# A change to a kernel

A Trainium2 kernel in raw Bass. Each change is traced through the code before it is run; then its result is given, and at the end why.

## The inputs

From the reference program:

~~~python
kernel_name = 'mk_hybrid_d1_jaxref_r8_cb97f6'
~~~

The reference program's inputs, by name, type and shape:

~~~text
L0_attn_a_x: float32 [8, 512, 128]
L0_attn_a_wq: float32 [128, 128]
L0_attn_a_bq: float32 [128]
L0_attn_a_wk: float32 [128, 128]
L0_attn_a_bk: float32 [128]
L0_attn_a_wv: float32 [128, 128]
L0_attn_a_bv: float32 [128]
L0_attn_a_wp: float32 [128, 128]
L0_attn_a_bp: float32 [128]
L0_attn_b_W_attn: float32 [128, 384]
L0_attn_b_b_attn: float32 [384]
L0_attn_b_W_proj: float32 [128, 128]
L0_attn_b_b_proj: float32 [128]
L0_ffn_Wq: float32 [128, 512]
L0_ffn_Wk: float32 [128, 512]
L0_ffn_Ws: float32 [128, 40]
L0_ffn_Wd: float32 [128, 40]
L0_ffn_Wv: float32 [5, 128, 64]
L0_ffn_Wo: float32 [5, 64, 128]
~~~

## The kernel

This version passes the check below. Parts that the changes do not touch are left out, as marked.

~~~python
import numpy as np
import concourse.bass as bass
from concourse import mybir
from contextlib import ExitStack
def attention_and_mixture(nc, x, wa, wp, ba, bv, bp, tab, wqk, wgv, wo, ident_in, mask_in, out):
    F32, F32R, BF = mybir.dt.float32, mybir.dt.float32r, mybir.dt.bfloat16
    ALU, ACT, AX = mybir.AluOpType, mybir.ActivationFunctionType, mybir.AxisListType
    B, T, C = x.shape
    P = 128
    NT = T // P
    ROUNDS = wa.shape[0]
    UNITS = ROUNDS * B
    LAST = UNITS + 3
    EPS = 1e-5
    HA, DA = 16, C // 16
    GA = 4
    SA = HA // GA
    SCALE_A = float(1.0 / np.sqrt(np.float32(DA)))
    SPLITS_Q = (0, 1, 0, 1, 2, 0)
    SPLITS_K = (0, 0, 1, 1, 0, 2)
    NSP = len(SPLITS_Q)
    ROWS_P1 = 96
    ROWS_P2 = ROWS_P1 + 2
    HF, DF, E = 8, 64, wo.shape[0] // 64
# ... lines 25 to 27 left out
    PAIRS = HF // 2
    NG = 2 * HF * E
    NX = E * DF
    ZCH = [(0, 128), (128, 256), (256, NX)]
# ... lines 32 to 43 left out
    with ctx:
# ... lines 45 to 48 left out
        class Signal:
            def __init__(self, name, per, unit=1, times=UNITS):
                self.sem = ctx.enter_context(nc.semaphore(name))
                self.per, self.unit, self.times = per, unit, times
                self.first = per * unit
            def at(self, j, n, lag=0):
                value = j * self.first + ((1 - lag) * self.per + n) * self.unit
                return min(max(value, 0), (self.times + 1) * self.first)
# ... lines 57 to 65 left out
        xl = sb("xl", [P, NT, C])
        xr = sb("xr", [P, NT, C])
        xn = sb("xn", [P, NT, C])
        xnT = sb("xnT", [C, T])
# ... lines 70 to 74 left out
        parts = sb("parts", [P, 2, 3, T], BF)
        Qs = sb("Qs", [ROWS_P2, HA, T], BF)
        Ks = sb("Ks", [ROWS_P2, HA, T], BF)
        Vs = sb("Vs", [P, NT, HA, DA + 1])
# ... lines 79 to 87 left out
        wqk_s = sb("wqk_s", [P, 2 * HF * DF])
        wgv_s = sb("wgv_s", [P, NG + NX])
        wo_s = sb("wo_s", [P, 3, C])
        Qf = sb("Qf", [P, PAIRS, T])
        Kf = sb("Kf", [P, PAIRS, T])
        Pq = sb("Pq", [P, 2, GF * NT, T])
        gate = sb("gate", [P, E, NT, 2 * HF])
        xv = sb("xv", [P, NT, NX])
# ... lines 96 to 112 left out
        ZT = parts[:, :, :, :].rearrange("p q c t -> p (q c t)").bitcast(F32).rearrange("p (c t) -> p c t", c=3)
        S1 = [pb("S1a"), pb("S1b"), pb("S1c")]
# ... lines 115 to 117 left out
        M0_USES = ["rows1",
                   "rows2", "ZT1", "F out",
                   "rows3", "A xnT", "A qp",
                   "A kp",
                   "A yNT", "F xnT", "F gate1", "F gate3", "F k0", "F k1",
                   "rows0", "F k2", "F k3"]
        M1_USES = ["YT6",
# ... lines 125 to 129 left out
                   "YT4", "F gate0", "F gate2", "F q0", "F q1",
                   "YT5", "F q2", "F q3"]
        N_BANKS = [NA_B] * SA + [NF_B] * SF
        NS = SA + SF
        STEPS = NA_B
        F_STEPS = [(6, 8), (6, 9), (7, 6), (7, 8)]
        V_STEPS = [(s, b) for s, bs in ((1, (8, 9)), (2, (1, 3, 5, 8)), (3, (0, 2, 4, 7)), (4, (0, 1, 3, 4, 5, 6, 7)),
                                        (5, (0, 1, 2)))
                   for b in bs]
        N1 = sum(N_BANKS)
        AHEAD = 2
        BEFORE2 = [sum(N_BANKS[:s]) for s in range(NS)]
        BEFORE1 = [sum(N_BANKS[i % NS] for i in range(AHEAD, AHEAD + s)) for s in range(NS)]
        m0_filled = Signal("m0_filled", len(M0_USES), times=LAST)
        m0_drained = Signal("m0_drained", len(M0_USES), times=LAST)
        m1_filled = Signal("m1_filled", len(M1_USES), times=LAST)
        m1_drained = Signal("m1_drained", len(M1_USES), times=LAST)
        s1_filled = Signal("s1_filled", N1, times=LAST)
        s1_read = Signal("s1_read", SA * NA_B, times=LAST)
        s2_filled = Signal("s2_filled", N1, times=LAST)
# ... lines 150 to 160 stand in the diff
        resA_stored = Signal("resA_stored", 1, 16)
        resF_stored = Signal("resF_stored", 1, 16)
        wa_loaded = Signal("wa_loaded", 4, 16)
        scattered = Signal("scattered", 2 * NSP, 16)
        rowsA_in = Signal("rowsA_in", 2 * SA, 16)
        maxF_ready = Signal("maxF_ready", SF * NF_B)
        expF_done = Signal("expF_done", SF * NF_B)
        resA_ready = Signal("resA_ready", 1)
        resF_ready = Signal("resF_ready", 1)
        varA_ready = Signal("varA_ready", 1)
        varF_ready = Signal("varF_ready", 1)
        rstdA_ready = Signal("rstdA_ready", 1)
        rstdF_ready = Signal("rstdF_ready", 1)
        xnA_ready = Signal("xnA_ready", 1)
        xnF_ready = Signal("xnF_ready", 1)
        rot_ready = Signal("rot_ready", 2)
        part0_ready = Signal("part0_ready", 2)
        rest1_ready = Signal("rest1_ready", 2)
        part1_ready = Signal("part1_ready", 2)
        part2_ready = Signal("part2_ready", 2)
# ... lines 181 to 200 left out
        def place(k, use):
            uses = M0_USES if use in M0_USES else M1_USES
            if k == UNITS + 1:
                late = [u for u in uses if u in ("ZT0", "ZT1", "ZT2", "F out")]
# ... lines 205 to 216 left out
            return signal.sem, signal.at(k, place(k, use))
        def steps_of_output(k):
            return ((3, 9), (4, 1)) if k == UNITS + 1 else ((1, 9), (2, 1))
        def s1_free(k, n):
            if n <= 0:
                return (s1_read.sem, s1_read.at(k, n, 0))
            slot = max(i for i in range(NS) if BEFORE1[i] < n)
            group, b = (slot + AHEAD) % NS, n - BEFORE1[slot]
            if group >= SA:
                return expF_done.sem, expF_done.at(k, (group - SA) * NF_B + b, 2)
            done = sum(N_BANKS[(i + AHEAD) % NS] for i in range(slot) if (i + AHEAD) % NS < SA) + b
            return s1_read.sem, s1_read.at(k, done)
        def parts_of(j):
            return dict(a=0 <= j - 1 < UNITS, f=0 <= j - 2 < UNITS, f_end=0 <= j - 3 < UNITS, a_prep=0 <= j < UNITS,
                        f_prep=0 <= j - 1 < UNITS)
        block = ctx.enter_context(nc.Block())
        @block.sync
        def _(sp):
# ... lines 235 to 252 stand in the diff
                    for i in range(2):
                        sp.dma_start(Qs[ROWS_P1 + i:ROWS_P1 + i + 1, GA * group:GA * group + GA, :],
                                     mrowA[i * GA * NT:(i + 1) * GA * NT, :]).then_inc(rowsA_in.sem, 16)
                if f_end:
                    sp.wait_ge(resA_ready.sem, resA_ready.at(j, 1, 2))
                    sp.dma_start(xr[:, :, :], stream(j - 3)).then_inc(xrF_loaded.sem, 16)
                if a:
                    rows(1)
# ... lines 261 to 271 stand in the diff
                    sp.wait_ge(resF_ready.sem, resF_ready.at(j, 1, 3))
                    sp.dma_start(stream(j - 3), res[:, :, :]).then_inc(resF_stored.sem, 16)
# ... lines 274 to 286 stand in the diff
                                         parts[:, qk, order[r], :]).then_inc(scattered.sem, 16)
                if a:
                    sp.wait_ge(resA_ready.sem, resA_ready.at(j, 1, 1))
                    sp.dma_start(stream(j - 1), res[:, :, :]).then_inc(resA_stored.sem, 16)
                if a_prep:
                    rows(0)
            for j in range(LAST):
                iteration(j, **parts_of(j))
            sp.wait_ge(resF_stored.sem, resF_stored.at(UNITS - 1, 1))
        @block.tensor
        def _(pe):
            for s in (m0_filled, m1_filled, s1_filled, s2_filled, y_filled):
                pe.sem_inc(s.sem, s.first)
            pe.wait_ge(consts_loaded.sem, 16 * NSET)
            pe.wait_ge(dve_init.sem, dve_init.per)
            pe.wait_ge(consts_cast.sem, consts_cast.per)
            def iteration(j, a, f, f_end, a_prep, f_prep):
                def skip(use):
                    pe.wait_ge(*free_for(j, use))
                    pe.sem_inc(is_full(use), 1)
                    pe.sem_inc(is_free(use), 1)
                def pass1(slot, b):
                    group, n = (slot + AHEAD) % NS, BEFORE1[slot] + b + 1
                    t = S1[(n - 1) % len(S1)]
                    if group >= SA and b % GF:
                        return
                    if not (a if slot < 2 else f if slot < 6 else a_prep):
                        if b == 0:
                            pe.wait_ge(*s1_free(j, n - 1))
                            pe.sem_inc(s1_filled.sem, N_BANKS[group])
                            if group < SA:
                                pe.sem_inc(s1_read.sem, N_BANKS[group])
                        return
                    if group == 0 and b == 0:
                        pe.wait_ge(scattered.sem, scattered.at(j, 2 * NSP))
# ... lines 322 to 328 stand in the diff
                            nc.tensor.matmul(t[:, col:col + keys], Qs[0:ROWS_P1, hh, qt * P:keys],
                                             Ks[0:ROWS_P1, hh, 0:keys], start=True, stop=False)
                            last = nc.tensor.matmul(t[:, col + qt * P:col + keys], identb[:, :], maskb[:, :],
                                                    start=False, stop=True)
                        last.then_inc(s1_filled.sem, 1)
                    else:
# ... lines 335 to 340 stand in the diff
                    n = BEFORE2[slot] + b + 1
                    t = S2[(n - 1) % len(S2)]
                    if not (a if slot < SA else f):
                        if b == 0:
                            pe.wait_ge(exps_done.sem, exps_done.at(j, n - 1))
# ... lines 346 to 351 stand in the diff
                    if slot < SA:
                        for h, kt, col in BANKS_A2[b]:
                            hh = GA * slot + h
                            last = nc.tensor.matmul(t[:, col:col + T - kt * P], Ks[0:ROWS_P2, hh, kt * P:kt * P + P],
                                                    Qs[0:ROWS_P2, hh, kt * P:T], start=True, stop=True)
                    else:
                        pe.wait_ge(expF_done.sem, expF_done.at(j, NF_B * (slot - SA) + b + 1, 2))
                        for kt in range(NT):
                            last = nc.tensor.transpose(t[:, kt * P:kt * P + P], Pq[:, slot % 2, b, kt * P:kt * P + P],
                                                       ident[:, :])
                    last.then_inc(s2_filled.sem, 1)
                def has_values(slot):
                    return f_end if slot == 0 else a if slot <= SA else f
                def values(slot, kt):
                    group = (slot - 1) % NS
                    if not has_values(slot):
                        if kt == 0:
                            pe.wait_ge(y_copied.sem, y_copied.at(j, slot))
                            pe.sem_inc(y_filled.sem, 1)
# ... lines 371 to 374 left out
                    if group < SA:
# ... lines 376 to 380 left out
                        for h in range(GA):
                            b, col = next((b, c) for b in range(NA_B) for hh, t, c in BANKS_A2[b] if (hh, t) == (h, kt))
                            last = nc.tensor.matmul(Y[32 * h:32 * h + DA + 1, kt * P:T], Vs[:, kt, GA * group + h, :],
                                                    PT[:, group % 2, b, col:col + T - kt * P],
                                                    start=(kt == 0), stop=(kt == NT - 1), tile_position=(0, 32 * h))
                    else:
                        if kt == 0:
                            pe.wait_ge(exps_done.sem, exps_done.at(j, BEFORE2[slot]))
# ... lines 389 to 396 left out
                def rows(group):
                    use = f"rows{group}"
                    if not (a_prep if group == 0 else a):
# ... lines 400 to 406 left out
                def value_transposes(slot):
                    use = f"YT{(slot - 2) % NS}"
                    if not (f_end if slot < 2 else a if slot < 2 + SA else f):
                        return skip(use)
                    pe.wait_ge(y_copied.sem, y_copied.at(j, slot))
                    pe.wait_ge(*free_for(j, use))
                    t = bank(use)
                    for i in range(NT):
                        last = nc.tensor.transpose(t[:, i * P:(i + 1) * P], ySB[:, i * P:(i + 1) * P], ident[:, :])
                    last.then_inc(is_full(use), 1)
                def xn_transposes(use, has):
                    if not has:
                        return skip(use)
                    if use == "A xnT":
                        pe.wait_ge(xnA_ready.sem, xnA_ready.at(j, 1))
                    else:
                        pe.wait_ge(xnF_ready.sem, xnF_ready.at(j, 1, 1))
                    pe.wait_ge(*free_for(j, use))
                    t = bank(use)
                    for i in range(NT):
                        last = nc.tensor.transpose(t[:, i * P:(i + 1) * P], xn[:, i, :], ident[:, :])
                    last.then_inc(is_full(use), 1)
                def a_project(use):
                    if not a_prep:
                        return skip(use)
                    if use == "A q":
                        pe.wait_ge(wa_loaded.sem, wa_loaded.at(j, 4))
                        pe.wait_ge(*drained(j, "A xnT"))
# ... lines 435 to 437 left out
                    nc.tensor.matmul(t[:, :], wa_s[:, w, :], xnT[:, :], start=True, stop=True).then_inc(is_full(use), 1)
                def a_project_values():
                    if not a_prep:
# ... lines 441 to 443 left out
                    for i in range(NT):
                        last = nc.tensor.matmul(t[:, i * C:(i + 1) * C], xnT[:, i * P:(i + 1) * P], wa_s[:, 4, :],
# ... lines 446 to 456 left out
                def a_output():
                    if not a:
                        return skip("A out")
                    pe.wait_ge(xrA_loaded.sem, xrA_loaded.at(j, 3, 1))
                    pe.wait_ge(*drained(j, "A yNT"))
                    pe.wait_ge(*free_for(j, "A out"))
                    t = bank("A out")
                    for i in range(NT):
                        last = nc.tensor.matmul(t[:, i * C:(i + 1) * C], yT[:, i * P:(i + 1) * P], wp_s[:, :],
                                                start=True, stop=True)
                    last.then_inc(is_full("A out"), 1)
                def f_project(p):
                    for i, use in enumerate((f"F q{p}", f"F k{p}")):
                        if not f_prep:
                            skip(use)
                            continue
                        pe.wait_ge(*free_for(j, use))
                        t = bank(use)
                        w0 = i * HF * DF + p * P
                        nc.tensor.matmul(t[:, :], wqk_s[:, w0:w0 + P], xnT[:, :], start=True,
                                         stop=True).then_inc(is_full(use), 1)
                def f_gates(i):
                    use = f"F gate{i}"
                    if not f_prep:
# ... lines 481 to 486 stand in the diff
                                     start=True, stop=True).then_inc(is_full(use), 1)
                def z_transposes(c):
                    use = f"ZT{c}"
                    if not f_end:
                        return skip(use)
                    if c == 0:
                        pe.wait_ge(z_acc.sem, z_acc.at(j, HF - 1, 3))
                    lo, hi = ZCH[c]
                    pe.wait_ge(*free_for(j, use))
                    t = bank(use)
                    for i in range(NT):
                        zi = Z[:, i, :, :].rearrange("p e d -> p (e d)")
                        last = nc.tensor.transpose(t[0:hi - lo, i * P:(i + 1) * P], zi[:, lo:hi], ident[:, :])
                    last.then_inc(is_full(use), 1)
                def f_output():
                    if not f_end:
                        return skip("F out")
                    pe.wait_ge(*drained(j, "ZT2"))
                    pe.wait_ge(*drained(j, "ZT1"))
                    pe.wait_ge(*free_for(j, "F out"))
                    t = bank("F out")
                    for i in range(NT):
                        for c, (lo, hi) in enumerate(ZCH):
                            last = nc.tensor.matmul(t[:, i * C:(i + 1) * C], ZT[0:hi - lo, c, i * P:(i + 1) * P],
                                                    wo_s[0:hi - lo, c, :], start=(c == 0), stop=(c == 2))
# ... lines 512 to 517 stand in the diff
                        if b < N_BANKS[slot]:
                            pass2(slot, b)
# ... lines 520 to 526 stand in the diff
                        if at == (2, 6):
                            a_project("A q")
                        if at == (2, 7):
                            a_project("A qp")
                        if at == (3, 4):
                            a_project("A k")
                            a_project("A kp")
                        if at == (5, 3):
                            a_project_values()
                        if at == (5, 2):
# ... lines 537 to 553 stand in the diff
                            z_transposes(1)
                            z_transposes(2)
                        if at == out_step:
                            f_output()
            for j in range(LAST):
                iteration(j, **parts_of(j))
        @block.scalar
        def _(act):
            for s in (exps_done, expF_done, y_copied, part0_ready, part1_ready, sig_e):
                act.sem_inc(s.sem, s.first)
            act.wait_ge(consts_loaded.sem, 16 * NSET)
            nc.scalar.activation(identb[:, :], ident[:, :], ACT.Copy).then_inc(consts_cast.sem, 1)
            nc.scalar.activation(maskb[:, :], maskf, ACT.Copy).then_inc(consts_cast.sem, 1)
            def iteration(j, a, f, f_end, a_prep, f_prep):
                def drain(use, dst, src):
                    act.wait_ge(*filled(j, use))
                    nc.scalar.activation(dst, src, ACT.Copy).then_inc(is_free(use), 1)
                def exps(slot, b):
                    n = BEFORE2[slot] + b + 1
                    if b == 0:
                        act.wait_ge(y_filled.sem, y_filled.at(j, slot))
                    act.wait_ge(s2_filled.sem, s2_filled.at(j, n))
# ... lines 576 to 584 left out
                def exps_f(slot, b):
# ... lines 586 to 590 left out
                    nc.scalar.activation(Pq[:, g % 2, b, :], S1[(n - 1) % len(S1)][:, :], ACT.Exp,
                                         bias=nmaxF[:, GF * g + h, qt:qt + 1],
                                         accum_out=denF[:, qt, GF * g + h:GF * g + h + 1]).then_inc(expF_done.sem, 1)
                def rows(group):
                    if not (a_prep if group == 0 else a):
                        return
                    act.wait_ge(rowsA_in.sem, rowsA_in.at(j, 2 * group, 1 if group else 0))
                    drain(f"rows{group}", mrowA[:, :], bank(f"rows{group}")[:, :].bitcast(BF)[0:2 * GA * NT, 0:P])
                def part0(qk):
                    act.wait_ge(rot_ready.sem, rot_ready.at(j, qk + 1))
                    if qk == 0:
                        act.wait_ge(scattered.sem, scattered.at(j, 0))
                    nc.scalar.activation(parts[:, qk, 0, :], rot, ACT.Copy).then_inc(part0_ready.sem, 1)
                def part1(qk):
                    act.wait_ge(rest1_ready.sem, rest1_ready.at(j, qk + 1))
                    nc.scalar.activation(parts[:, qk, 1, :], rot2, ACT.Copy).then_inc(part1_ready.sem, 1)
                def f_copies(p):
                    act.wait_ge(expF_done.sem, expF_done.at(j, NF_B * (p + 1), 2))
                    act.wait_ge(*filled(j, f"F q{p}"))
                    nc.scalar.activation(Qf[:, p, :], bank(f"F q{p}")[:, :], ACT.Copy,
                                         scale=SCALE_F).then_inc(is_free(f"F q{p}"), 1)
                    drain(f"F k{p}", Kf[:, p, :], bank(f"F k{p}")[:, :])
                def f_gates(i):
                    use = f"F gate{i}"
                    if i == 0:
                        act.wait_ge(v_mult.sem, v_mult.at(j, v_mult.per, 2))
                    act.wait_ge(*filled(j, use))
                    nc.scalar.activation(gate[:, :, i, :], bank(use)[:, 0:NG].rearrange("p (e g) -> p e g", e=E), ACT.Copy)
                    nc.scalar.activation(xv[:, i, :], bank(use)[:, NG:NG + NX], ACT.Copy).then_inc(is_free(use), 1)
                z_step, out_step = steps_of_output(j)
                for slot in range(NS):
                    for b in range(STEPS):
                        if 2 <= slot < 6 and 1 <= b <= NF_B and f:
                            exps_f(slot, b - 1)
                        if b < N_BANKS[slot] and (a if slot < SA else f):
                            exps(slot, b)
                        at = (slot, b)
                        if b == 8 and (f_end if slot == 0 else a if slot <= SA else f):
                            act.wait_ge(y_filled.sem, y_filled.at(j, slot + 1))
                            nc.scalar.activation(ySB[:, :], Y[:, :], ACT.Copy).then_inc(y_copied.sem, 1)
                        if at == (5, 2) and a:
                            drain("A yNT", yT[:, :], bank("A yNT")[:, :])
                        if b == 3 and (slot + 1) % NS < SA:
                            rows((slot + 1) % NS)
                        if at == (2, 5) and a_prep:
                            act.wait_ge(*filled(j, "A v", 1))
                            act.wait_ge(*filled(j, "F k3", 1))
                            drain("A xnT", xnT[:, :], bank("A xnT")[:, :])
                        if at in ((2, 9), (3, 9)) and a_prep:
# ... lines 640 to 645 stand in the diff
                        if at in F_STEPS and f_prep:
                            f_copies(F_STEPS.index(at))
                        if at == (6, 5) and f_prep:
                            f_gates(0)
                            f_gates(1)
                        if at == (6, 6) and f_prep:
                            f_gates(2)
                            f_gates(3)
                        if at == z_step and f_end:
                            for c in range(3):
                                lo, hi = ZCH[c]
                                if c == 0:
                                    act.wait_ge(scattered.sem, scattered.at(j, 0))
                                drain(f"ZT{c}", ZT[0:hi - lo, c, :], bank(f"ZT{c}")[0:hi - lo, :])
                        if at == (6, 7) and f_prep:
                            act.wait_ge(*drained(j, "F gate2"))
                            act.wait_ge(*drained(j, "F gate3"))
                            nc.scalar.activation(wv_s[:, :, :, :].rearrange("p e t h -> p (e t) h"),
                                                 gate[:, :, :, 0:HF].rearrange("p e t h -> p (e t) h"),
                                                 ACT.Exp, scale=-1.0).then_inc(sig_e.sem, 1)
            for j in range(LAST):
                iteration(j, **parts_of(j))
        @block.vector
        def _(dve):
            for s in (m0_drained, m1_drained, s1_read, maxF_ready, resA_ready, resF_ready, varA_ready, varF_ready, xnA_ready,
# ... lines 671 to 683 stand in the diff
                    for i in range(NT):
                        last = nc.vector.bn_stats(stats[:, i, :], src[:, i, :])
                    last.then_inc(chain.sem, 1)
                    dve.wait_ge(chain.sem, chain.at(j, 1, lag))
                    for i in range(NT):
                        last = nc.vector.bn_aggr(mv[:, i, :], stats[:, i, :])
                    last.then_inc(chain.sem, 1)
                    dve.wait_ge(chain.sem, chain.at(j, 2, lag))
                    nc.vector.tensor_scalar(var_eps[:, :], mv[:, :, 1], EPS, None, ALU.add).then_inc(var_ready.sem, 1)
                def normalise(src, rstd_ready, xn_ready, lag):
                    dve.wait_ge(rstd_ready.sem, rstd_ready.at(j, 1, lag))
                    for i in range(NT):
                        last = nc.vector.tensor_scalar(xn[:, i, :], src[:, i, :], mv[:, i, 0:1], rstd[:, i:i + 1],
                                                       ALU.subtract, ALU.mult)
                    last.then_inc(xn_ready.sem, 1)
                def rotate(qk, half):
                    use = (("A q", "A qp"), ("A k", "A kp"))[qk][half]
                    if qk == 0 and half == 0:
                        dve.wait_ge(wa_loaded.sem, wa_loaded.at(j, 4))
                    if qk and half == 0:
                        dve.wait_ge(part2_ready.sem, part2_ready.at(j, 1))
                    dve.wait_ge(*filled(j, use))
                    nc.vector.scalar_tensor_tensor((rot, rot2)[half], bank(use)[:, :],
                                                   ba_s[:, 2 * qk + half:2 * qk + half + 1], tab_s[:, half, :],
                                                   ALU.add, ALU.mult).then_inc(is_free(use), 1)
                    if half:
                        for use in (("A q", "A qp"), ("A k", "A kp"))[qk]:
                            dve.wait_ge(*drained(j, use))
                        nc.vector.tensor_tensor(rot, rot, rot2, ALU.add).then_inc(rot_ready.sem, 1)
                def a_values():
                    dve.wait_ge(y_filled.sem, y_filled.at(j, SA + 1))
                    dve.wait_ge(*filled(j, "A v"))
                    nc.vector.tensor_tensor(
                        Vs[:, :, :, 0:DA], bank("A v")[:, :].rearrange("p (t h d) -> p t h d", t=NT, h=HA),
                        bv_s[:, :].rearrange("p (h d) -> p h d", h=HA).unsqueeze(1).broadcast_to([P, NT, HA, DA]),
                        ALU.add).then_inc(is_free("A v"), 1)
                def maxima(slot, b):
                    group, n = (slot + AHEAD) % NS, BEFORE1[slot] + b + 1
                    dve.wait_ge(s1_filled.sem, s1_filled.at(j, n))
                    t = S1[(n - 1) % len(S1)]
# ... lines 724 to 739 left out
                def split_maxima(group, lag):
# ... lines 741 to 746 left out
                    dve.wait_ge(*filled(j, f"rows{before}", 1 if group == 1 else 0))
# ... lines 748 to 751 left out
                def a_norm(g):
                    dve.wait_ge(*filled(j, f"YT{g}"))
                    v = bank(f"YT{g}")[:, :].rearrange("p (t h r) -> p t h r", t=NT, h=GA)
                    nc.vector.reciprocal(recA[:, :, :], v[:, :, :, DA]).then_inc(normA_chain.sem, 1)
                    dve.wait_ge(normA_chain.sem, normA_chain.at(j, g + 1, 1))
                    nc.vector.tensor_tensor(
                        yN[:, :, GA * DA * g:GA * DA * (g + 1)].rearrange("p t (h d) -> p t h d", h=GA), v[:, :, :, 0:DA],
                        recA[:, :, :].unsqueeze(3).broadcast_to([P, NT, GA, DA]),
# ... lines 760 to 767 left out
                def f_compare(e):
                    if e == 0:
                        dve.wait_ge(*drained(j, "F gate2"))
                        dve.wait_ge(*drained(j, "F gate3"))
# ... lines 772 to 815 left out
                def f_mix_weights():
                    dve.wait_ge(expF_done.sem, expF_done.at(j, expF_done.per, 2))
# ... lines 818 to 824 left out
                def f_mix(g, h, lag):
# ... lines 826 to 831 left out
                    if hh == 1:
                        dve.wait_ge(v_acc.sem, v_acc.at(j, v_acc.per, lag))
                    if hh > 2:
                        dve.wait_ge(z_acc.sem, z_acc.at(j, hh - 2, lag))
                    nc.vector.tensor_tensor(ztmp[:, hh % 2, :, :, :] if hh else Z[:, :, :, :],
                                            y[:, :, h:h + 1, :].broadcast_to([P, NT, E, DF]),
                                            wz[:, :, :, hh].rearrange("p e t -> p t e").unsqueeze(3).broadcast_to([P, NT, E, DF]),
                                            ALU.mult).then_inc(z_mult.sem, 1)
                    if h == GF - 1:
                        dve.wait_ge(z_mult.sem, z_mult.at(j, GF * g + GF, lag))
                        dve.sem_inc(is_free(f"YT{SA + g}"), 1)
                def f_output():
                    dve.wait_ge(xrF_loaded.sem, xrF_loaded.at(j, 1, 3))
                    dve.wait_ge(resA_stored.sem, resA_stored.at(j, 1, 2))
                    dve.wait_ge(*filled(j, "F out"))
                    nc.vector.tensor_tensor(res[:, :, :].rearrange("p t c -> p (t c)"), bank("F out")[:, :],
                                            xr[:, :, :].rearrange("p t c -> p (t c)"), ALU.add).then_inc(resF_ready.sem, 1)
                    dve.wait_ge(resF_ready.sem, resF_ready.at(j, 1, 3))
                    dve.sem_inc(is_free("F out"), 1)
                z_step, out_step = steps_of_output(j)
                for slot in range(NS):
# ... lines 853 to 858 stand in the diff
                        at = (slot, b)
                        if b in (1, 3) and slot in (0, 1, 6, 7) and (f if slot > 1 else f_end):
                            if (slot, b) == (6, 1):
                                f_mix_weights()
                            f_mix((slot - 2) % NS - SA, b // 2, 3 if slot < 2 else 2)
                        if at == (1, 6) and a_prep:
                            dve.wait_ge(xlA_loaded.sem, xlA_loaded.at(j, 1))
                            variances(xl, lnA_chain, varA_ready, 0)
                        if at in ((2, 6), (2, 7), (3, 5), (3, 6)) and a_prep:
                            rotate(*divmod(((2, 6), (2, 7), (3, 5), (3, 6)).index(at), 2))
                        if at == (1, 9) and a_prep:
                            normalise(xl, rstdA_ready, xnA_ready, 0)
                        if at == (5, 9) and f_prep:
                            normalise(res, rstdF_ready, xnF_ready, 1)
                        if at == (5, 3) and a_prep:
                            a_values()
                        if at == (5, 5) and a:
                            a_output()
                        if at in ((6, 7), (6, 8)) and f_prep:
                            for e in ((0, 1), (2, 3, 4))[b - 7]:
                                f_compare(e)
                        if at in ((6, 9), (7, 0)) and f_prep:
                            f_count(slot - 6)
                        if at in ((7, 1), (7, 2), (7, 9)) and f_prep:
                            f_sigmoid((1, 2, 9).index(b))
                        if at in V_STEPS and f:
                            f_value_product(*divmod(V_STEPS.index(at), E))
                        if at == out_step and f_end:
                            f_output()
                        if at == (5, 7) and f_prep:
                            variances(res, lnF_chain, varF_ready, 1)
                        if b == 0 and 2 <= slot < 2 + SA and a:
                            a_norm(slot - 2)
            for j in range(LAST):
                iteration(j, **parts_of(j))
        @block.gpsimd
# ... lines 895 to 900 stand in the diff
                    pool.wait_ge(exps_done.sem, exps_done.at(j, BEFORE2[slot] + b + 1))
                    tiles = PT[:, slot % 2, b, :].rearrange("p (k c) -> p k c", c=P)
                    if len(BANKS_A2[b]) == 2:
                        v, pattern = tiles[:, 0::BANKS_A2[b][1][2] // P, :], [[0, 2], [1, P]]
                    else:
                        v, pattern = tiles[:, 0, :], [[1, P]]
                    last = nc.gpsimd.affine_select(out=v, in_=v, compare_op=ALU.is_ge, fill=0.0, base=0,
                                                   pattern=pattern, channel_multiplier=-1)
                    last.then_inc(masked.sem, 1)
                def deviations(var_ready, rstd_ready, lag):
                    pool.wait_ge(var_ready.sem, var_ready.at(j, 1, lag))
                    nc.gpsimd.tensor_tensor(rstd[:, :], var_eps[:, :], minus_half[:, :], ALU.pow).then_inc(rstd_ready.sem, 1)
                def rest1(qk):
                    pool.wait_ge(part0_ready.sem, part0_ready.at(j, qk + 1))
                    nc.gpsimd.tensor_tensor(rot2, rot, parts[:, qk, 0, :], ALU.subtract).then_inc(rest1_ready.sem, 1)
                def part2(qk):
                    pool.wait_ge(part1_ready.sem, part1_ready.at(j, qk + 1))
                    nc.gpsimd.tensor_tensor(parts[:, qk, 2, :], rot2, parts[:, qk, 1, :],
                                            ALU.subtract).then_inc(part2_ready.sem, 1)
# ... lines 920 to 937 left out
                for slot in range(NS):
                    for b in range(STEPS):
# ... lines 940 to 942 left out
                        if at == (1, 6) and a_prep:
                            deviations(varA_ready, rstdA_ready, 0)
                        if at in ((2, 9), (3, 9)) and a_prep:
                            rest1(slot - 2)
                        if at in ((3, 3), (4, 3)) and a_prep:
                            part2(slot - 3)
                        if at == (4, 8) and a:
                            pool.wait_ge(xrA_loaded.sem, xrA_loaded.at(j, 3, 1))
                            pool.wait_ge(resF_stored.sem, resF_stored.at(j, 1, 3))
                            nc.gpsimd.tensor_tensor(res[:, :, :], xr[:, :, :],
# ... lines 953 to 956 left out
                        if at == (5, 7) and f_prep:
# ... lines 958 to 962 left out
def kernel(L0_attn_a_x, L0_attn_a_wq, L0_attn_a_bq, L0_attn_a_wk, L0_attn_a_bk, L0_attn_a_wv, L0_attn_a_bv, L0_attn_a_wp,
# ... lines 964 to 968 left out
    B, T, C = x.shape
# ... lines 970 to 991 left out
    E, _, DH = Wv.shape
    HE = L0_ffn_Ws.shape[1]
    gates = np.concatenate([np.asarray(w).reshape(C, HE // E, E) for w in (L0_ffn_Ws, L0_ffn_Wd)], 1)
    arrays = {
# ... lines 996 to 1002 left out
        "wqk": np.concatenate([np.asarray(L0_ffn_Wq), np.asarray(L0_ffn_Wk)], 1),
        "wgv": np.concatenate([gates.transpose(0, 2, 1).reshape(C, 2 * HE), Wv.transpose(1, 0, 2).reshape(C, E * DH)], 1),
        "wo": Wo.reshape(E * DH, C),
# ... lines 1006 to 1012 left out
    args.append(nc.dram_tensor("out_x", (B, T, C), mybir.dt.float32, kind="ExternalOutput").ap())
# ... lines 1014 to 1016 left out
~~~

## The check

Each version is built for the chip and then run in the instruction-level simulator with its race detector on. The run must end, and the outputs must be finite and agree with the reference within bounds. A version can fail by a data race, a semaphore race, a deadlock, NaN or inf, wrong values, a read of memory that it has not written, or a refusal by the build. The simulator fills memory that was never written with NaN and refuses most reads of bytes that still belong to an earlier tile. The race detector takes semaphore waits and drains, with what follows from them, as order. Queue order serves between TensorE's matmuls and transposes, except in the row-tile case below; on another engine it does not order a compute instruction's write after an earlier compute instruction's read, whatever the distance. It also counts as data races, when nothing orders them, two engines on one PSUM bank and 32-partition quadrant, reads included; two matmuls from different row tiles of one tiling mode into one bank and quadrant; and two Pool instructions in which different Q7 cores both read or both write the same 16 partitions, the cores being counted from each operand's start partition. A wait on an engine's compute instruction covers its earlier compute instructions. Most reads of SBUF or PSUM bytes last written under another tensor's name are refused, padding included.

## Change 1, to the kernel above

~~~diff
--- before.py
+++ after.py
@@ -150,11 +150,13 @@
         exps_done = Signal("exps_done", N1, times=LAST)
         y_filled = Signal("y_filled", NS, times=LAST)
         y_copied = Signal("y_copied", NS, times=LAST)
-        NSET = 6
+        NSET = 2
         consts_loaded = Signal("consts_loaded", NSET, 16)
-        x_copied = Signal("x_copied", B, 16)
+        weights_loaded = Signal("weights_loaded", 4, 16)
+        ones_ready = Signal("ones_ready", 1)
+        rows_zeroed = Signal("rows_zeroed", 2)
         consts_cast = Signal("consts_cast", 2)
-        dve_init = Signal("dve_init", 6)
+        dve_init = Signal("dve_init", 3)
         xlA_loaded = Signal("xlA_loaded", 1, 16)
         xrA_loaded = Signal("xrA_loaded", 3, 16)
         xrF_loaded = Signal("xrF_loaded", 1, 16)
@@ -235,18 +237,12 @@
             for s in (xlA_loaded, xrA_loaded, xrF_loaded, resA_stored, resF_stored, wa_loaded, scattered,
                       rowsA_in):
                 sp.sem_inc(s.sem, s.first)
-            for b in range(B):
-                sp.dma_start(out[b], x[b]).then_inc(x_copied.sem, 16)
             sp.dma_start(ident[:, :], ident_in).then_inc(consts_loaded.sem, 16)
             sp.dma_start(maskf, mask_in).then_inc(consts_loaded.sem, 16)
-            sp.dma_start(wqk_s[:, :], wqk).then_inc(consts_loaded.sem, 16)
-            sp.dma_start(wgv_s[:, :], wgv).then_inc(consts_loaded.sem, 16)
-            sp.dma_start(wo_s[:, 0:2, :], wo[0:256, :].rearrange("(c p) n -> p c n", p=P)).then_inc(consts_loaded.sem, 16)
-            sp.dma_start(wo_s[0:NX - 256, 2, :], wo[256:NX, :]).then_inc(consts_loaded.sem, 16)
-            sp.wait_ge(x_copied.sem, 16 * B)
-            sp.wait_ge(dve_init.sem, dve_init.per)
             def stream(u):
                 return out[u % B].rearrange("(t p) c -> p t c", p=P)
+            def stream_in(u):
+                return (x if u < B else out)[u % B].rearrange("(t p) c -> p t c", p=P)
             def iteration(j, a, f, f_end, a_prep, f_prep):
                 def rows(group):
                     sp.wait_ge(*drained(j, f"rows{group}"))
@@ -261,11 +257,16 @@
                 if a_prep:
                     sp.wait_ge(xnA_ready.sem, xnA_ready.at(j, 1, 1))
                     sp.wait_ge(resF_stored.sem, resF_stored.at(j, 1, 4))
-                    sp.dma_start(xl[:, :, :], stream(j)).then_inc(xlA_loaded.sem, 16)
+                    sp.dma_start(xl[:, :, :], stream_in(j)).then_inc(xlA_loaded.sem, 16)
                     sp.wait_ge(*drained(j, "A v", 1))
                     for dst, src in ((wa_s, wa), (ba_s, ba), (bv_s, bv), (tab_s, tab)):
                         dst = dst[:, :] if len(dst.shape) == 2 else dst[:, :, :]
                         sp.dma_start(dst, src[j // B]).then_inc(wa_loaded.sem, 16)
+                if j == 0:
+                    sp.dma_start(wqk_s[:, :], wqk).then_inc(weights_loaded.sem, 16)
+                    sp.dma_start(wgv_s[:, :], wgv).then_inc(weights_loaded.sem, 16)
+                    sp.dma_start(wo_s[:, 0:2, :], wo[0:256, :].rearrange("(c p) n -> p c n", p=P)).then_inc(weights_loaded.sem, 16)
+                    sp.dma_start(wo_s[0:NX - 256, 2, :], wo[256:NX, :]).then_inc(weights_loaded.sem, 16)
                 if a:
                     rows(2)
                 if f_end:
@@ -274,13 +275,15 @@
                 if a:
                     sp.wait_ge(resF_ready.sem, resF_ready.at(j, 1, 3))
                     sp.wait_ge(resA_ready.sem, resA_ready.at(j, 1, 2))
-                    sp.dma_start(xr[:, :, :], stream(j - 1)).then_inc(xrA_loaded.sem, 16)
+                    sp.dma_start(xr[:, :, :], stream_in(j - 1)).then_inc(xrA_loaded.sem, 16)
                     sp.dma_start(wp_s[:, :], wp[(j - 1) // B]).then_inc(xrA_loaded.sem, 16)
                     sp.dma_start(bp_s[:, :], bp[(j - 1) // B]).then_inc(xrA_loaded.sem, 16)
                     rows(3)
                 if a_prep:
+                    if j == 0:
+                        sp.wait_ge(rows_zeroed.sem, rows_zeroed.per)
                     sp.wait_ge(s2_filled.sem, s2_filled.at(j, BEFORE2[SA]))
-                    for qk, (dst, order) in enumerate(((Qs, SPLITS_Q), (Ks, SPLITS_K))):
+                    for qk, (dst, order) in enumerate(((Qs, SPLITS_Q), (Ks, SPLITS_K))[:1 if j < 2 else 2]):
                         sp.wait_ge(part2_ready.sem, part2_ready.at(j, qk + 1))
                         for r in range(NSP):
                             sp.dma_start(dst[DA * r:DA * r + DA, :, :],
@@ -322,7 +325,8 @@
                     if group == SA and b == 0:
                         pe.wait_ge(*drained(j, "F q3", 1))
                         pe.wait_ge(*drained(j, "F k3", 1))
-                    pe.wait_ge(*s1_free(j, (n if group < SA else n + 1) - len(S1)))
+                    alone = group >= SA and j == UNITS + 1
+                    pe.wait_ge(*s1_free(j, (n if group < SA or alone else n + 1) - len(S1)))
                     if group < SA:
                         for h, qt, col in BANKS_A1[b]:
                             hh, keys = GA * group + h, (qt + 1) * P
@@ -335,6 +339,8 @@
                         pair, qt = group - SA, b // GF
                         for h in range(GF):
                             own = slice(DF * h, DF * h + DF)
+                            if alone and h:
+                                pe.wait_ge(*s1_free(j, n + h - len(S1)))
                             nc.tensor.matmul(S1[(n - 1 + h) % len(S1)][:, :], Qf[own, pair, qt * P:qt * P + P],
                                              Kf[own, pair, :], start=True, stop=True).then_inc(s1_filled.sem, 1)
                 def pass2(slot, b):
@@ -346,6 +352,8 @@
                             pe.sem_inc(s2_filled.sem, N_BANKS[slot])
                             pe.sem_inc(exps_done.sem, N_BANKS[slot])
                         return
+                    if b == 0 and slot == 0:
+                        pe.wait_ge(ones_ready.sem, 1)
                     if b == 0 and slot < SA:
                         pe.wait_ge(rowsA_in.sem, rowsA_in.at(j, 2 * slot + 2, 1))
                     pe.wait_ge(exps_done.sem, exps_done.at(j, n - len(S2)))
@@ -481,6 +489,7 @@
                         return skip(use)
                     pe.wait_ge(*free_for(j, use))
                     if i == 0:
+                        pe.wait_ge(weights_loaded.sem, 16 * weights_loaded.per)
                         pe.wait_ge(*drained(j, "F xnT"))
                     t = bank(use)
                     nc.tensor.matmul(t[:, 0:NG + NX], xnT[:, i * P:(i + 1) * P], wgv_s[:, :],
@@ -512,6 +521,14 @@
                     last.then_inc(is_full("F out"), 1)
                 z_step, out_step = steps_of_output(j)
                 for slot in range(NS):
+                    early = j == 1 and slot == SA + 2
+                    if early:
+                        value_transposes(slot)
+                        xn_transposes("F xnT", f_prep)
+                        for i in range(NT):
+                            f_gates(i)
+                        for p in range(PAIRS // 2):
+                            f_project(p)
                     for b in range(STEPS):
                         if b < N_BANKS[(slot + AHEAD) % NS]:
                             pass1(slot, b)
@@ -520,7 +537,7 @@
                         if b % 2 == 1 and b < 2 * NT:
                             values(slot, b // 2)
                         at = (slot, b)
-                        if b == 0:
+                        if b == 0 and not early:
                             value_transposes(slot)
                         if at == (2, 4):
                             xn_transposes("A xnT", a_prep)
@@ -537,17 +554,17 @@
                             a_y_transposes()
                         if at == (5, 4):
                             a_output()
-                        if at == (6, 1):
+                        if at == (6, 1) and not early:
                             xn_transposes("F xnT", f_prep)
                         if b == 3 and (slot + 1) % NS < SA:
                             rows((slot + 1) % NS)
-                        if at == (6, 5):
+                        if at == (6, 5) and not early:
                             f_gates(0)
                             f_gates(1)
-                        if at == (6, 6):
+                        if at == (6, 6) and not early:
                             f_gates(2)
                             f_gates(3)
-                        if at in F_STEPS:
+                        if at in F_STEPS and not early:
                             f_project(F_STEPS.index(at))
                         if at == z_step:
                             z_transposes(0)
@@ -640,6 +657,14 @@
                             part0(slot - 2)
                         if at in ((3, 3), (4, 3)) and a_prep:
                             part1(slot - 3)
+                        if at == (4, 4) and a_prep and j < 2:
+                            if j == 0:
+                                act.wait_ge(rows_zeroed.sem, rows_zeroed.per)
+                            act.wait_ge(s2_filled.sem, s2_filled.at(j, BEFORE2[SA]))
+                            act.wait_ge(part2_ready.sem, part2_ready.at(j, 2))
+                            for r in range(NSP):
+                                nc.scalar.dma_start(Ks[DA * r:DA * r + DA, :, :],
+                                                    parts[:, 1, SPLITS_K[r], :]).then_inc(scattered.sem, 16)
                         if at == (6, 1) and f_prep:
                             act.wait_ge(*filled(j, "A v"))
                             drain("F xnT", xnT[:, :], bank("F xnT")[:, :])
@@ -671,13 +696,9 @@
                       xnF_ready, rot_ready, nmb_ready, v_mult, z_mult, lnA_chain, lnF_chain, maxA_chain,
                       normA_chain, pick_chain, mix_chain):
                 dve.sem_inc(s.sem, s.first)
-            nc.vector.memset(Qs[:, :, :], 0.0).then_inc(dve_init.sem, 1)
-            nc.vector.memset(Ks[:, :, :], 0.0).then_inc(dve_init.sem, 1)
             nc.vector.memset(Y[:, :], 0.0).then_inc(dve_init.sem, 1)
             nc.vector.memset(Vs[:, :, :, :], 1.0).then_inc(dve_init.sem, 1)
             nc.vector.memset(minus_half[:, :], -0.5).then_inc(dve_init.sem, 1)
-            dve.wait_ge(dve_init.sem, 5)
-            nc.vector.memset(Ks[ROWS_P1:ROWS_P2, :, :], 1.0).then_inc(dve_init.sem, 1)
             dve.wait_ge(dve_init.sem, dve_init.per)
             def iteration(j, a, f, f_end, a_prep, f_prep):
                 def variances(src, chain, var_ready, lag):
@@ -853,6 +874,8 @@
                     nxt = (slot + 1) % NS
                     if nxt < SA and (a if nxt else a_prep):
                         split_maxima(nxt, 1 if nxt else 0)
+                    if j == 0 and slot == SA:
+                        nc.vector.memset(Ks[ROWS_P1:ROWS_P2, :, :], 1.0).then_inc(ones_ready.sem, 1)
                     for b in range(STEPS):
                         if b < N_BANKS[(slot + AHEAD) % NS] and (a if slot < 2 else f if slot < 6 else a_prep):
                             maxima(slot, b)
@@ -895,6 +918,8 @@
         def _(pool):
             for s in (rstdA_ready, rstdF_ready, outA_chain, rest1_ready, part2_ready, masked, v_acc, z_acc):
                 pool.sem_inc(s.sem, s.first)
+            for rows in (Qs, Ks):
+                nc.gpsimd.memset(rows[0:ROWS_P1, :, :], 0.0).then_inc(rows_zeroed.sem, 1)
             pool.wait_ge(dve_init.sem, dve_init.per)
             def iteration(j, a, f, f_end, a_prep, f_prep):
                 def mask(slot, b):
~~~

### Trace

1. The diff, in order.
 - Signals: `NSET` 6→2; new `weights_loaded` (4×16), `ones_ready` (1), `rows_zeroed` (2); `dve_init` 6→3; `x_copied` gone.
 - SP prologue: the copy x→out, the four weight DMAs and two waits leave. `stream_in` reads x for u < B; it serves `xl` and the A load of `xr`. The weights load at j == 0.
 - Scatter: SP sends only Qs for j < 2, after `rows_zeroed` at j == 0. ACT sends Ks for j < 2 at (4, 4).
 - PE pass1: `alone` splits the S1 bank wait in two. Pass2 waits `ones_ready`; `f_gates(0)` waits `weights_loaded`.
 - PE order: at j == 1, slot 6, YT4, F xnT, four gates and F q/k 0 and 1 go before the b loop (banks M0, M1).
 - DVE: the Qs/Ks memsets leave; ones go into Ks rows 96..97 at j == 0, slot 4. Pool: zeros go into rows 0..95 of Qs and Ks.

2. DRAM `out`. Does any load read `out` before a store? `xl` at j loads unit j and `xr` in the A phase loads unit j-1; both take x while the unit is below B. The F load `stream(j - 3)` reads the A result that `stream(j - 1)` stored two iterations earlier. For u ≥ B the previous round's F store has filled `out[u % B]`, under the unchanged wait `resF_stored.at(j, 1, 4)`. The removed copy was only a first writer; none of the retained loads needs its bytes. Closed.

3. Constants and weights. PE and ACT wait `16 * NSET` = 32, and exactly ident and maskf increment that semaphore. `wgv_s` is first read in `f_gates(0)`, after `weights_loaded` ≥ 64, the sum of all four DMAs. `wqk_s` is read in `f_project`, always later on PE: (6,8) after (6,5), or after the gates in the early block. `wo_s` is read in `f_output` at j ≥ 3. The first real `f_gates` is j = 1; at j = 0 it returns by `skip`. Closed.

4. `dve_init`. Three memsets remain: Y, Vs, minus_half; per = 3 matches. SP no longer waits for it. Its DMA targets in the printed lines are xl, wa_s, ba_s, bv_s, tab_s, the weights, xr, wp_s, bp_s, Qs and Ks; none is Y, Vs or minus_half. The placement of `maskf` is left out, but SP had no wait for `consts_cast` before either, so nothing ordered by that was removed.

5. Who writes Qs and Ks before the first read? The scatter writes `DA * r` to `DA * r + DA`, r = 0..5. `xnT` has C partitions, so C ≤ 128 and DA ≤ 8, at most 48 rows. Rows above that up to 95 depend on the Pool zeros. Pool has no PSUM operand here; both memsets start at partition 0, so each partition belongs to the same core in both. SP waits `rows_zeroed` ≥ 2 before Q DMAs; ACT waits the same before K DMAs. PE reads both in pass1 of group 0, slot 6 of j = 0, after `scattered.at(0, 12)`. That wait follows both chains, so it also follows the memsets.

6. Rows 96..97. Pass1 reads only `[0:ROWS_P1]`. Pass2 reads 0:98, first at j = 1. Ks rows come from the DVE memset, and PE waits `ones_ready` ≥ 1 at slot 0. The Pool memset stops at 95 and the scatter lower still, so the DVE write meets nobody. Qs rows come from `rows(group)`: two DMAs per group, each GA heads × T columns. Pass2 waits `rowsA_in.at(j, 2 * slot + 2, 1)`; group 0 is sent at j-1, groups 1..3 at j. Every head is covered before its read. Closed.

7. K scatter on ACT. Its source `parts[:, 1, ...]` has parts 0 and 1 from ACT and part 2 from Pool. `part2_ready.at(j, 2)` follows `part1_ready`, which follows the ACT copies. Is the old Ks still being read? At j = 1 pass2 reads it through slot 3; ACT waits `s2_filled.at(j, BEFORE2[SA])`, and this covers PE's earlier pass1 reads too. The next overwrite of `parts` is `part0(0)`, which waits `scattered.at(j, 0)`, the full earlier total.

8. Counts on `scattered`. The slice gives one entry for j < 2 and two afterwards: 6 + 6 = 12 increments of 16 each iteration. The Trainium skill's DMA page warns that in-flight DMAs sharing one semaphore can satisfy a partial count with each other's increments. Are the printed waits partial? They are `at(j, 0)` and `at(j, 2 * NSP)`, whole-iteration totals. Can j = 1 DMAs start before those of j = 0 end? Both issuers wait for s2_filled of j = 1, after PE waited `scattered.at(0, 12)` at slot 6 of j = 0. So no mixture meets a wait.

9. Can ACT hang at (4, 4)? It needs Pool's `part2(1)` at (4, 3), which needs ACT's `part1(1)` at (4, 3), already issued in program order. Pool's preceding masks need `exps_done` of slots 0..3, all before ACT's (4, 4). The s2 count needs PE up to slot 3, whose exponentials ACT has also done; at j = 0 PE's skip adds them. SP's Q scatter is not needed by ACT's wait. Closed.

10. Early block, bank order. M1 lists YT4, F gate0, F gate2, F q0, F q1, YT5, F q2, F q3. The block gives YT4, gate0, gate2, q0, q1. M0 lists F xnT, gate1, gate3, k0, k1, rows0, k2, k3; the block gives the first five. `PAIRS // 2` = 2, so p = 0, 1; p = 2, 3 remain at (7, 6), (7, 8), where `early` is false. NT gates must be 4: the original calls are 0..3. Every suppressed call is done once.

11. Early block, deadlock. PE must see q0 and k0 drained before q1 and k1, so ACT must pass (6, 8) while PE has issued nothing of slot 6's loop. At j = 1, f is false, so ACT has no `exps_f`, no `exps`, no ySB copy there. (6, 1) needs A v, filled in slot 5. `f_gates(0)` waits `v_mult.at(1, per, 2)` = per·(1 − 1 + 1) = per, the initial value. `f_copies(0)` waits `expF_done.at(1, NF_B, 2)` = NF_B, below the initial SF·NF_B. The gates and q0/k0 come from PE's block itself. ACT therefore advances.

12. F xnT in the block needs `xnF_ready` from DVE (5, 9), which needs Pool (5, 7) and DVE (5, 7). DVE's slot 5 has no maxima, since f is false; its A out comes from PE (5, 4). DVE then waits at (6, 0) for S1, but PE's block needs nothing from DVE after (5, 9). YT4 is a skip at j = 1, so ySB is not read before its time. No cycle.

13. `alone`, j = UNITS + 1. For h = 0 the target is bank (n-1) % 3, whose last user is n-3, and the wait is for n-3. For h = 1 it is bank n % 3, last user n-2, with its own wait for n+1-3. Rows 0..63 and 64..127 of Qf are different row tiles, but the two banks differ, and a reused bank is freed through `expF_done` or `s1_read`. Slot 2's first waits refer to skipped group 3, whose `s1_read` PE has added; the slot 0 and 1 skips wait on earlier reads in turn. Does `expF_done` for n-3 cover DVE's maximum? The exponential takes `nmaxF` as bias; its wait is in lines left out, but the value of that very bank's maximum is its operand. No fault in the printed lines.

14. Legality: the ACT DMA has the same shapes and dtype (BF to BF, no cast) as SP's, and ACT is an HWDGE issuer by the Trainium skill's DMA page. The DVE memset starts at partition 96, as the old one did.

15. Weighing: no suspicion led to a fault. The riskiest new access is ACT's write of Ks beside SP's Qs scatter on one semaphore. It is closed by `act.wait_ge(s2_filled.sem, s2_filled.at(j, BEFORE2[SA]))` before it and PE's `scattered.at(j, 2 * NSP)` after it. The early block is next, closed by f being false at j = 1. The forecast is a pass, with some doubt for the parts left out.

Verdict before the run: it passes the check (chance of passing: 86 in 100).

### Result

The version passed the check.

## Why change 1 passed

A near version read memory that it had not written, or went out of bounds:

~~~text
RuntimeError: Attempt to read data for sbuf tensor Qs (id: 25) accessed memory that's partially uninitialized
~~~

From that version to this one:

~~~diff
--- before.py
+++ after.py
@@ -155,4 +155,5 @@
         weights_loaded = Signal("weights_loaded", 4, 16)
         ones_ready = Signal("ones_ready", 1)
+        rows_zeroed = Signal("rows_zeroed", 2)
         consts_cast = Signal("consts_cast", 2)
         dve_init = Signal("dve_init", 3)
@@ -280,4 +281,6 @@
                     rows(3)
                 if a_prep:
+                    if j == 0:
+                        sp.wait_ge(rows_zeroed.sem, rows_zeroed.per)
                     sp.wait_ge(s2_filled.sem, s2_filled.at(j, BEFORE2[SA]))
                     for qk, (dst, order) in enumerate(((Qs, SPLITS_Q), (Ks, SPLITS_K))[:1 if j < 2 else 2]):
@@ -656,4 +659,6 @@
                             part1(slot - 3)
                         if at == (4, 4) and a_prep and j < 2:
+                            if j == 0:
+                                act.wait_ge(rows_zeroed.sem, rows_zeroed.per)
                             act.wait_ge(s2_filled.sem, s2_filled.at(j, BEFORE2[SA]))
                             act.wait_ge(part2_ready.sem, part2_ready.at(j, 2))
@@ -914,4 +919,6 @@
             for s in (rstdA_ready, rstdF_ready, outA_chain, rest1_ready, part2_ready, masked, v_acc, z_acc):
                 pool.sem_inc(s.sem, s.first)
+            for rows in (Qs, Ks):
+                nc.gpsimd.memset(rows[0:ROWS_P1, :, :], 0.0).then_inc(rows_zeroed.sem, 1)
             pool.wait_ge(dve_init.sem, dve_init.per)
             def iteration(j, a, f, f_end, a_prep, f_prep):
~~~

The easiest place to break is the zero fill of the padding. Pass 1 reads `Qs[0:ROWS_P1, hh, qt * P:keys]` and the same 96 rows of `Ks`, while the scatter writes only `DA * r` to `DA * r + DA` for six values of r. Since `xnT` has C partitions, C is at most 128, DA at most 8, and the scatter fills at most 48 rows. With the two DVE memsets removed, the rest has one writer: `nc.gpsimd.memset(rows[0:ROWS_P1, :, :], 0.0)`.

The near version lacks that loop, and its message says a read of `Qs` met memory that is "partially uninitialized". This fits the pass 1 read of group 0 at j == 0, slot 6; the message does not name the instruction, so that is likely.

The fill must also land before the scatter writes the low rows. Both issuers hold `wait_ge(rows_zeroed.sem, rows_zeroed.per)` at j == 0, SP for Qs and ACT for Ks. PE then waits `scattered.at(j, 2 * NSP)`, which at j == 0 is (12 + 12) * 16 = 384 and needs all twelve DMAs, so it follows both memsets. Dropping only those waits is not run.

The deciding rule, that most reads of never-written SBUF bytes are refused, comes from the check and the message.

On a chip. No chip run of this version is shown, and a pass in the simulator leaves that open.

The trace in hindsight. The forecast was right. Step 5 decided it: it counted at most 48 scattered rows, gave the remainder up to 95 to the Pool zeros, and ordered memset, scatter and read. Step 15 names the Ks scatter on ACT as riskiest, while the near run broke at the zero fill; step 5 had closed that. One inaccurate list: step 4, "Its DMA targets in the printed lines are xl, wa_s", omits `ident` and the stores to `out`, neither of which is Y, Vs or `minus_half`. It also omits `maskf`, whose placement is in left-out lines; the old SP code issued that DMA before its `dve_init` wait too, so the change removed no order there and the point stands. Steps 9, 12 and 13 rested partly on left-out lines: Pool's loop head, Pool's `(5, 7)` body and the wait inside `exps_f`. The pass settles these for the simulator's run, as it does the early block at j == 1 and the split `alone` wait.

To carry over. When a full-tile clear is removed or moved to another engine, compare the rows the matmul reads with the rows the later DMAs fill, and find both the writer of the remainder and the waits that place it before those DMAs and the read.
